# A change to a kernel

A Trainium2 kernel in Tile for eight cores. Each change is traced through the code before it is run; then its result is given, and at the end why.

## The reference

~~~python
import numpy as np
import jax
import jax.numpy as jnp
def _softmax(x, axis=-1):
    return jax.nn.softmax(x, axis=axis)
def _gelu(x):
    return jax.nn.gelu(x, approximate=True)
def _silu(x):
    return jax.nn.silu(x)
def _sigmoid(x):
    return jax.nn.sigmoid(x)
def _layernorm(x, axis=-1, eps=1e-05):
    m = jnp.mean(x, axis=axis, keepdims=True)
    v = jnp.var(x, axis=axis, keepdims=True)
    return (x - m) / jnp.sqrt(v + eps)
def _scatter_add(tgt, idx, src, axis=0):
    return tgt.at[idx].add(src)
def _segment_sum(src, seg, n):
    return jax.ops.segment_sum(src, seg, n)
kernel_name = 'mk_flamingo_gated_d1_seqx_r4_35ea8f'
def setup_float32(seed: int=0):
    np.random.seed(seed)
    _w = jnp.asarray
    def _rec_inputs():
        import jax
        import jax.numpy as jnp
        _rk = jax.random.key(0)
        x = -0.000125 + 0.9999 * jax.random.normal(jax.random.fold_in(_rk, 1), (2, 512, 1024), jnp.float32)
        _lenS = 512 - jax.random.randint(jax.random.fold_in(_rk, 7), (2,), 0, max(1, 512 // 4) + 1, jnp.int32)
        _lenS2 = 1024 - jax.random.randint(jax.random.fold_in(_rk, 8), (2,), 0, max(1, 1024 // 4) + 1, jnp.int32)
        _ctx_4096P = jax.random.normal(jax.random.fold_in(_rk, 11), (2, 16, 1024), jnp.float32)
        _ctx_4096c = jax.random.dirichlet(jax.random.fold_in(_rk, 511), 0.3 * jnp.ones((16,), jnp.float32), (2, 1024))
        _ctx_4096t = jnp.einsum('bsk,bkd->bsd', _ctx_4096c, _ctx_4096P)
        _ctx_4096t = _ctx_4096t * jax.lax.rsqrt(jnp.mean(jnp.square(_ctx_4096t)) + 1e-12) * 0.953939
        ctx_4096 = -5.72187e-05 + 0.999849 * (_ctx_4096t + 0.3 * jax.random.normal(jax.random.fold_in(_rk, 611), (2, 1024, 1024), jnp.float32))
        _g = jax.random.normal(jax.random.fold_in(_rk, 9001), (2, 1), jnp.float32)
        _g = jnp.sign(_g) * jnp.maximum(jnp.abs(_g), 1.0) + (_g == 0) * 1.0
        g_xattn = _g[0]
        g_ffn = _g[1]
        return (x, ctx_4096, g_xattn, g_ffn)
    x, ctx_4096, g_xattn, g_ffn = _rec_inputs()
    def _L0_xattn_setup():
        import jax, jax.numpy as jnp
        import numpy as np
        QMIN = 0.0
        QMAX = 255.0
        def fake_quant(x, scale, zp):
            s = scale.reshape(())
            z = zp.reshape(())
            q = jnp.clip(jnp.round(x / s + z), QMIN, QMAX)
            return (q - z) * s
        key = jax.random.key(0)
        k1, k2 = jax.random.split(key)
        B, M, K, N = (4, 512, 1024, 1024)
        x1 = jax.random.normal(k1, (B, M, K), dtype=jnp.float32)
        x2 = jax.random.normal(k2, (B, K, N), dtype=jnp.float32)
        x1_scale = jnp.full((1,), 8.0 / 255.0, dtype=jnp.float32)
        x1_zp = jnp.full((1,), 128.0, dtype=jnp.float32)
        x2_scale = jnp.full((1,), 8.0 / 255.0, dtype=jnp.float32)
        x2_zp = jnp.full((1,), 128.0, dtype=jnp.float32)
        return {'x1': x1, 'x2': x2, 'x1_scale': x1_scale, 'x1_zp': x1_zp, 'x2_scale': x2_scale, 'x2_zp': x2_zp}
    _L0_xattn_all = _L0_xattn_setup()
    _L0_xattn_in = {k: v for k, v in _L0_xattn_all.items() if k in ('x1_scale', 'x1_zp', 'x2_scale', 'x2_zp')}
    del _L0_xattn_all
    def _L0_ffn_setup():
        import jax, jax.numpy as jnp
        import numpy as np
        IMAGE_START_POS = 34
        Q_START = IMAGE_START_POS + 144 + 1
        Q_END = -1
        LORA_ALPHA = 32
        LORA_RANK = 16
        SCALING = LORA_ALPHA / LORA_RANK
        key = jax.random.key(0)
        ks = jax.random.split(key, 7)
        B_, S, D, O, E, R = (4, 512, 1024, 1024, 8, LORA_RANK)
        s = 0.02
        return {'x': jax.random.normal(ks[0], (B_, S, D), jnp.float32), 'W': jax.random.normal(ks[1], (O, D), jnp.float32) * s, 'b': jax.random.normal(ks[2], (O,), jnp.float32) * s, 'A': jax.random.normal(ks[3], (E, R, D), jnp.float32) * s, 'B': jax.random.normal(ks[4], (E, O, R), jnp.float32) * s, 'router_W': jax.random.normal(ks[5], (E, D), jnp.float32) * s, 'router_b': jax.random.normal(ks[6], (E,), jnp.float32) * s}
    _L0_ffn_all = _L0_ffn_setup()
    _L0_ffn_in = {k: v for k, v in _L0_ffn_all.items() if k in ('W', 'b', 'A', 'B', 'router_W', 'router_b')}
    del _L0_ffn_all
    return {'x': x, 'ctx_4096': ctx_4096, 'g_xattn': g_xattn, 'g_ffn': g_ffn, 'L0_xattn_x1_scale': _L0_xattn_in['x1_scale'], 'L0_xattn_x1_zp': _L0_xattn_in['x1_zp'], 'L0_xattn_x2_scale': _L0_xattn_in['x2_scale'], 'L0_xattn_x2_zp': _L0_xattn_in['x2_zp'], 'L0_ffn_W': _L0_ffn_in['W'], 'L0_ffn_b': _L0_ffn_in['b'], 'L0_ffn_A': _L0_ffn_in['A'], 'L0_ffn_B': _L0_ffn_in['B'], 'L0_ffn_router_W': _L0_ffn_in['router_W'], 'L0_ffn_router_b': _L0_ffn_in['router_b']}
def reference_float32(x, ctx_4096, g_xattn, g_ffn, L0_xattn_x1_scale, L0_xattn_x1_zp, L0_xattn_x2_scale, L0_xattn_x2_zp, L0_ffn_W, L0_ffn_b, L0_ffn_A, L0_ffn_B, L0_ffn_router_W, L0_ffn_router_b):
    import jax
    import jax.numpy as jnp
    def _L0_xattn_ref(x1, x2, x1_scale, x1_zp, x2_scale, x2_zp):
        import jax, jax.numpy as jnp
        import numpy as np
        QMIN = 0.0
        QMAX = 255.0
        def fake_quant(x, scale, zp):
            s = scale.reshape(())
            z = zp.reshape(())
            q = jnp.clip(jnp.round(x / s + z), QMIN, QMAX)
            return (q - z) * s
        q1 = fake_quant(x1, x1_scale, x1_zp)
        q2 = fake_quant(x2, x2_scale, x2_zp)
        return jnp.matmul(q1, q2)
    def _L0_ffn_ref(x, W, b, A, B, router_W, router_b):
        import jax, jax.numpy as jnp
        import numpy as np
        IMAGE_START_POS = 34
        Q_START = IMAGE_START_POS + 144 + 1
        Q_END = -1
        LORA_ALPHA = 32
        LORA_RANK = 16
        SCALING = LORA_ALPHA / LORA_RANK
        x_q = x[:, Q_START:Q_END, :]
        q = x_q.mean(axis=1)
        logits = q @ router_W.T + router_b
        routing = jax.nn.softmax(logits, axis=-1)
        base = x @ W.T + b
        t = jnp.einsum('bsd,erd->bser', x, A)
        lora = jnp.einsum('bser,eor,be->bso', t, B, routing) * SCALING
        return base + lora
    x = x + jnp.tanh(g_xattn[0]) * _L0_xattn_ref(_layernorm(x, axis=-1), ctx_4096, L0_xattn_x1_scale, L0_xattn_x1_zp, L0_xattn_x2_scale, L0_xattn_x2_zp)
    x = x + jnp.tanh(g_ffn[0]) * _L0_ffn_ref(_layernorm(x, axis=-1), L0_ffn_W, L0_ffn_b, L0_ffn_A, L0_ffn_B, L0_ffn_router_W, L0_ffn_router_b)
    return x
_drawn_inputs = setup_float32
def setup_float32(seed=0):
    import zlib
    import numpy as np
    out = dict(_drawn_inputs(seed))
    spreads = {}
    factors = {'L0_ffn_b': 62.838,
     'L0_ffn_A': 8.0,
     'L0_ffn_B': 8.0,
     'L0_ffn_router_W': 8.0,
     'L0_ffn_router_b': 27.816}
    for name, (base, spread) in spreads.items():
        noise = np.random.default_rng([zlib.crc32(name.encode()), seed]).standard_normal(out[name].shape)
        drawn = base * np.exp(spread * noise) if base else spread * noise
        out[name] = jnp.asarray(drawn.astype(out[name].dtype))
    for name, factor in factors.items():
        out[name] = (out[name] * factor).astype(out[name].dtype)
    return out
def setup_inputs():
    return {k: jnp.asarray(v).astype(jnp.bfloat16) for k, v in setup_float32(0).items()}
def reference(**inputs):
    out = reference_float32(**{k: v.astype(jnp.float32) for k, v in inputs.items()})
    return jax.tree.map(lambda v: v.astype(jnp.bfloat16), out)
~~~

## The kernel

This version passes the check below.

~~~python
from concourse import mybir, bass
from concourse.libnrt import logical_to_physical_core_id, get_dma_mask_from_physical, PhysicalAddress
ET = mybir.EngineType
ALU = mybir.AluOpType
AF = mybir.ActivationFunctionType
BF = mybir.dt.bfloat16
HF = mybir.dt.float16
F32 = mybir.dt.float32
AX = mybir.AxisListType
def input_shard_spec():
    return {
        "x": ("core_a", ("core_b", "hbm"), None),
        "ctx_4096": ("core_a", None, "hbm"),
        "L0_ffn_W": (("hbm", "core_a", "core_b"), None),
        "L0_ffn_b": ("hbm",),
        "L0_ffn_B": (None, "hbm", None),
    }
class Arm:
    def __init__(self, arm):
        base = arm.logical - arm.logical % 8
        self.me = arm.logical % 8
        self.phys = [logical_to_physical_core_id(base + r) for r in range(8)]
        self.pas = [PhysicalAddress.from_phys(p) for p in self.phys]
    def mask(self, a, b):
        return get_dma_mask_from_physical(self.phys[a], self.phys[b])
    def send(self, cc, dst, src, sem, r, mask=None, **kw):
        m = self.mask(self.me, r) if mask is None else mask
        cc.remote_dma(dst, src, remote_sem=sem, pid=self.pas[r].pnc, routing_id=self.pas[r].rid, dma_engine_mask=m, **kw)
    def send8(self, cc, dst, src, sem, r, **kw):
        far = 0
        for o in (2, 4, 6):
            m = self.mask(self.me, self.me ^ o)
            if bin(m).count("1") <= 8:
                far |= m
        m = self.mask(self.me, r)
        if bin(m).count("1") > 8 and bin(m & ~far).count("1") >= 8:
            m &= ~far
        m = sum([1 << i for i in range(16) if m >> i & 1][:8])
        self.send(cc, dst, src, sem, r, mask=m, **kw)
    def eng(self, a, b):
        return bin(self.mask(a, b)).count("1")
def kernel(tc, ins, outs):
    nc = tc.nc
    x, ctx, W, Am, Bm = ins["x"], ins["ctx_4096"], ins["L0_ffn_W"], ins["L0_ffn_A"], ins["L0_ffn_B"]
    rW, rb, fb = ins["L0_ffn_router_W"], ins["L0_ffn_router_b"], ins["L0_ffn_b"]
    out = outs[0]
    V, S, G, P = nc.vector, nc.scalar, nc.gpsimd, nc.tensor
    with tc.sbuf_pool(name="sb", bufs=1) as sb, \
            tc.psum_pool(name="pacc", bufs=3) as pacc, \
            tc.psum_pool(name="ptp", bufs=4) as ptp, \
            tc.psum_pool(name="psm", bufs=1) as psm:
        x_sb = sb.tile([128, 2, 512], BF, name="x_sb")
        c_sb = sb.tile([128, 8, 512], BF, name="c_sb")
        w_sb = sb.tile([128, 1024], BF, name="w_sb")
        a_sb = sb.tile([128, 1024], BF, name="a_sb")
        b_sb = sb.tile([128, 8, 4, 16], BF, name="b_sb")
        rw_sb = sb.tile([8, 1024], BF, name="rw_sb")
        fb_sb = sb.tile([128, 512], BF, name="fb_sb")
        sc16 = sb.tile([128, 6], BF, name="sc16")
        rb16 = sb.tile([128, 8], BF, name="rb16")
        cv = ctx[0, :, :].rearrange("(k p) n -> p k n", p=128)
        def bc(k, n):
            return ins[k][:].rearrange("(o k) -> o k", o=1).to_broadcast([128, n])
        def sld(eng, i, k):
            eng.dma_start(out=sc16[:, i:i + 1], in_=bc(k, 1))
        def T(shape, dt, name):
            return sb.tile(shape, dt, name=name)
        ones_b = T([128, 128], BF, "ones_b")
        idf, idb = T([128, 128], HF, "idf"), T([128, 128], BF, "idb")
        ones = T([128, 512], HF, "ones")
        tmp1 = T([128, 512], F32, "tmp1")
        ind, mk, nhalf = T([128, 8], F32, "ind"), T([128, 2, 2, 2], F32, "mk"), T([128, 2], F32, "nhalf")
        xo, qTo, qTm = T([128, 512], BF, "xo"), T([128, 8, 128], HF, "qTo"), T([128, 8, 128], HF, "qTm")
        st, stm, stt = T([128, 3, 2], F32, "st"), T([128, 2, 2], F32, "stm"), T([128, 2, 2], F32, "stt")
        yTm, tTm = T([128, 2, 4, 128], BF, "yTm"), T([128, 2, 128], BF, "tTm")
        nwm = T([128, 1], F32, "nwm")
        wTo = T([128, 2, 512], BF, "wTo")
        wc, wjk = T([128, 1024], BF, "wc"), T([128, 1024], BF, "wjk")
        ac, asum, nam = T([128, 512], BF, "ac"), T([128, 1], F32, "asum"), T([128, 1], F32, "nam")
        rwr = T([128, 8, 8], BF, "rwr")
        ajk = T([128, 1024], BF, "ajk")
        lg, lgm, rv, ov = T([128, 8], F32, "lg"), T([128, 4, 8], F32, "lgm"), T([128, 2, 4, 2, 512], BF, "rv"), T([128, 2, 512], BF, "ov")
        sc, th, inv2, zb = T([128, 6], F32, "sc"), T([128, 2], F32, "th"), T([128, 1], F32, "inv2"), T([128, 2], F32, "zb")
        nzb, gs, ncz, s1q, s12 = T([128, 1], F32, "nzb"), T([128, 1], F32, "gs"), T([128, 1], F32, "ncz"), T([128, 2], F32, "s1q"), T([128, 1], F32, "s12")
        st1, mv, vs, aa = T([128, 12], F32, "st1"), T([128, 2], F32, "mv"), T([128, 1], F32, "vs"), T([128, 1], F32, "aa")
        nm1, bb, q1 = T([128, 1], F32, "nm1"), T([128, 1], F32, "bb"), T([128, 1024], HF, "q1")
        wT, qc = T([128, 2, 4, 4, 128], BF, "wT"), T([128, 8, 512], HF, "qc")
        xp, corr = T([128, 2, 512], F32, "xp"), T([128, 2], F32, "corr")
        x2, sqj, yTo = T([128, 2, 512], BF, "x2"), T([128, 512], BF, "sqj"), T([128, 2, 4, 128], BF, "yTo")
        aT, bT, b2, rwT = T([128, 4, 128], BF, "aT"), T([128, 512], BF, "bT"), T([128, 4, 128], BF, "b2"), T([128, 4, 8], BF, "rwT")
        ssq, va, rlm = T([128, 2], F32, "ssq"), T([128, 2], F32, "va"), T([128, 2, 8], F32, "rlm")
        rstd, R8, mks = T([128, 2], F32, "rstd"), T([128, 2, 8], HF, "R8"), T([128, 2], F32, "mks")
        tTo, tTs0, tTs = T([128, 2, 128], BF, "tTo"), T([128, 2, 128], BF, "tTs0"), T([128, 2, 128], BF, "tTs")
        fbt, x2b, thr = T([128, 512], BF, "fbt"), T([128, 2, 512], BF, "x2b"), T([128, 2], F32, "thr")
        ls, nmx, ex, sm1 = T([128, 8], F32, "ls"), T([128, 1], F32, "nmx"), T([128, 8], F32, "ex"), T([128, 1], F32, "sm1")
        ri, exs, rsel, dm = T([128, 1], F32, "ri"), T([128, 8], F32, "exs"), T([128, 1], F32, "rsel"), T([128, 1], F32, "dm")
        def f2(ap):
            return ap.rearrange("p a b -> p (a b)")
        with tc.manual_schedule():
            nc.sync.dma_start(out=x_sb[:, 0, :], in_=x[0, :, 0:512])
            nc.sync.dma_start(out=x_sb[:, 1, :], in_=x[0, :, 512:1024])
            V.memset(dm[:], 0.0)
            S.activation(out=dm[:], in_=dm[:], func=AF.Tanh)
            V.memset(ones[:], 1.0)
            G.memset(ones_b[:], 1.0)
            sld(nc.sync, 0, "L0_xattn_x1_scale")
            sld(nc.sync, 2, "L0_xattn_x2_scale")
            nc.sync.dma_start(out=c_sb[:, 0:2, :], in_=cv[:, 0:2, :])
            sld(nc.sync, 3, "L0_xattn_x2_zp")
            sld(nc.sync, 1, "L0_xattn_x1_zp")
            nc.sync.dma_start(out=c_sb[:, 2:4, :], in_=cv[:, 2:4, :])
            nc.sync.dma_start(out=c_sb[:, 4:6, :], in_=cv[:, 4:6, :])
            nc.sync.dma_start(out=c_sb[:, 6:8, :], in_=cv[:, 6:8, :])
            sld(nc.sync, 4, "g_xattn")
            sld(nc.sync, 5, "g_ffn")
            nc.sync.dma_start(out=rw_sb[:], in_=rW[:, :])
            nc.sync.dma_start(out=a_sb[:], in_=Am[:, :, :].rearrange("e r d -> (e r) d"))
            nc.sync.dma_start(out=b_sb[:].rearrange("p e j r -> p e (j r)"), in_=Bm[:, :, :].rearrange("e (p j) r -> p e (j r)", j=4))
            nc.sync.dma_start(out=fb_sb[:], in_=bc("L0_ffn_b", 512))
            nc.sync.dma_start(out=rb16[:], in_=bc("L0_ffn_router_b", 8))
            pid_a = nc.scalar.partition_id()
            pid_v = nc.vector.partition_id()
            G.dma_start(out=w_sb[:], in_=W[:, :])
            G.memset(idf[:], 0.0)
            G.affine_select(out=idf[:], in_=idf[:], compare_op=ALU.not_equal, fill=1.0, base=0, pattern=[[-1, 128]], channel_multiplier=1)
            V.tensor_copy(out=idb[:], in_=idf[:])
            G.memset(nhalf[:], -0.5)
            G.memset(ind[:], 2.0)
            G.affine_select(out=ind[:], in_=ind[:], compare_op=ALU.is_ge, fill=0.0, base=0, pattern=[[-16, 8]], channel_multiplier=1)
            G.affine_select(out=ind[:], in_=ind[:], compare_op=ALU.is_ge, fill=0.0, base=15, pattern=[[16, 8]], channel_multiplier=-1)
            with tc.collective(replica_groups=[list(range(8))], shared_outs=[wT[:], xo[:], qTm[:], stm[:], lgm[:], yTm[:], tTm[:], rv[:]], sems=19) as cc:
                s_x, s_q, s_st, s_y, s_t, s_l, s_o, s_w, s_lw = cc.sems[0], cc.sems[1], cc.sems[2], cc.sems[3:5], cc.sems[5], cc.sems[6], cc.sems[7:15], cc.sems[15:17], cc.sems[17]
                s_lg = cc.sems[18]
                def sends(f):
                    for arm in tc.SwitchCoreId([ET.Pool], n=128):
                        f(Arm(arm))
                sm = psm.tile([128, 512], F32, name="sm")
                def warm(n):
                    for i in range(n):
                        P.matmul(out=sm[:, 384:512], lhsT=ones[:, 0:128], rhs=ones[:, 0:128], start=True, stop=True)
                warm(54)
                V.bn_stats(out=st1[:, 0:6], in_=x_sb[:, 0, :])
                V.bn_stats(out=st1[:, 6:12], in_=x_sb[:, 1, :])
                G.tensor_tensor(out=s1q[:, 0:1], in0=sc16[:, 0:1], in1=sc16[:, 0:1], op=ALU.mult)
                G.tensor_scalar(out=s1q[:, 1:2], in0=s1q[:, 0:1], scalar1=1e-5, scalar2=None, op0=ALU.mult)
                V.bn_aggr(out=mv[:], in_=st1[:])
                V.reciprocal(out=inv2[:], in_=sc16[:, 2:3])
                V.tensor_scalar(out=nm1[:], in0=mv[:, 0:1], scalar1=-1.0, scalar2=None, op0=ALU.mult)
                V.tensor_scalar(out=vs[:], in0=mv[:, 1:2], scalar1=s1q[:, 0:1], scalar2=s1q[:, 1:2], op0=ALU.mult, op1=ALU.add)
                V.tensor_scalar(out=zb[:, 1:2], in0=sc16[:, 3:4], scalar1=1024.0, scalar2=None, op0=ALU.add)
                G.tensor_tensor(out=aa[:], in0=vs[:], in1=nhalf[:, 0:1], op=ALU.pow)
                V.tensor_scalar(out=zb[:, 0:1], in0=sc16[:, 1:2], scalar1=1024.0, scalar2=None, op0=ALU.add)
                S.activation(out=wjk[:], in_=w_sb[:], func=AF.Copy, scale=-1.0 / 1024, accum_out=nwm[:])
                def c1(eng, k):
                    if eng is S:
                        S.activation(out=qc[:, k:k + 2, :], in_=c_sb[:, k:k + 2, :], func=AF.Identity, bias=zb[:, 1:2], scale=inv2[:])
                    else:
                        V.tensor_scalar(out=qc[:, k:k + 2, :], in0=c_sb[:, k:k + 2, :], scalar1=inv2[:], scalar2=zb[:, 1:2], op0=ALU.mult, op1=ALU.add)
                def c2(k):
                    V.tensor_scalar(out=qc[:, k:k + 2, :], in0=qc[:, k:k + 2, :], scalar1=1024.0, scalar2=1279.0, op0=ALU.max, op1=ALU.min)
                c1(S, 0)
                G.tensor_tensor(out=s12[:], in0=sc16[:, 0:1], in1=sc16[:, 2:3], op=ALU.mult)
                G.tensor_scalar(out=nzb[:], in0=zb[:, 0:1], scalar1=-1.0, scalar2=None, op0=ALU.mult)
                G.tensor_scalar(out=ncz[:], in0=s12[:], scalar1=zb[:, 1:2], scalar2=-1.0, op0=ALU.mult, op1=ALU.mult)
                G.memset(mk[:], 1.0 / 332.0)
                for t in range(2):
                    sg, b0 = (128, 0) if t == 0 else (-128, 128)
                    m4 = mk[:, :, :, t]
                    G.affine_select(out=m4, in_=m4, compare_op=ALU.is_ge, fill=0.0, base=b0 - 179, pattern=[[256, 2], [sg, 2]], channel_multiplier=1)
                    G.affine_select(out=m4, in_=m4, compare_op=ALU.is_ge, fill=0.0, base=510 - b0, pattern=[[-256, 2], [-sg, 2]], channel_multiplier=-1)
                V.tensor_scalar(out=wc[:], in0=w_sb[:], scalar1=nwm[:], scalar2=None, op0=ALU.add)
                tpw = ptp.tile([128, 8, 128], BF, name="tp")
                for k in range(8):
                    P.transpose(out=tpw[:, k, :], in_=wc[:, k * 128:(k + 1) * 128], identity=idb[:])
                tph = []
                hs = [slice(i * 512, (i + 1) * 512) for i in range(2)]
                V.scalar_tensor_tensor(out=bb[:], in0=nm1[:], scalar=aa[:], in1=zb[:, 0:1], op0=ALU.mult, op1=ALU.add)
                V.tensor_scalar(out=q1[:], in0=f2(x_sb[:]), scalar1=aa[:], scalar2=bb[:], op0=ALU.mult, op1=ALU.add)
                for i in range(2):
                    V.tensor_scalar(out=q1[:, hs[i]], in0=q1[:, hs[i]], scalar1=1024.0, scalar2=1279.0, op0=ALU.max, op1=ALU.min)
                    tp = ptp.tile([128, 8, 128], HF, name="tp")
                    for k in range(4):
                        P.transpose(out=tp[:, k, :], in_=q1[:, (4 * i + k) * 128:(4 * i + k + 1) * 128], identity=idf[:])
                    tph.append(tp)
                c1(S, 2)
                c2(0)
                V.tensor_scalar(out=qTo[:, 0:4, :], in0=tph[0][:, 0:4, :], scalar1=zb[:, 0:1], scalar2=None, op0=ALU.subtract)
                S.activation(out=qTo[:, 4:8, :], in_=tph[1][:, 0:4, :], func=AF.Identity, bias=nzb[:])
                S.activation(out=th[:], in_=sc16[:, 4:6], func=AF.Tanh)
                S.activation(out=gs[:], in_=th[:, 0:1], func=AF.Copy, scale=s12[:])
                for i in range(2):
                    off = (pid_a % 2) * 4 if i == 0 else 4 - (pid_a % 2) * 4
                    S.activation(out=wTo[:, i, :], in_=f2(tpw[:, bass.ds(off, 4), :]), func=AF.Copy)
                def q_send(A):
                    A.send(cc, f2(qTm[:]), f2(qTo[:]), s_q, A.me ^ 1, local_sem=s_l)
                    for i, d in ((0, 6), (0, 2), (1, 6), (1, 2), (0, 4), (1, 4)):
                        A.send8(cc, wT[:, i, A.me // 2, :, :].rearrange("p k n -> p (k n)"), wTo[:, i, :], s_w[i], A.me ^ d, local_sem=s_lw)
                    A.send(cc, xo[:], x_sb[:, 1 - A.me % 2, :], s_x, A.me ^ 1, local_sem=s_l)
                    cc.wait_inc(s_l, 32, acquire_for_writing=[qTo[:], x_sb[:]])
                    cc.wait_inc(s_lw, 24, acquire_for_writing=[wTo[:]])
                    for i in range(2):
                        G.tensor_copy(out=wT[:, i, A.me // 2, :, :].rearrange("p k n -> p (k n)"), in_=wTo[:, i, :])
                sends(q_send)
                S.activation(out=ajk[:], in_=a_sb[:], func=AF.Copy, scale=-1.0 / 1024, accum_out=nam[:])
                c2(2)
                c1(V, 4)
                c2(4)
                for k in (6, 7):
                    V.tensor_scalar(out=qc[:, k, :], in0=c_sb[:, k, :], scalar1=inv2[:], scalar2=zb[:, 1:2], op0=ALU.mult, op1=ALU.add)
                for k in (6, 7):
                    V.tensor_scalar(out=qc[:, k, :], in0=qc[:, k, :], scalar1=1024.0, scalar2=1279.0, op0=ALU.max, op1=ALU.min)
                hv = pid_v % 2
                acc = [pacc.tile([128, 512], F32, name="acc") for _ in range(2)]
                def g1_rows(t, qT):
                    for k in range(8):
                        P.matmul(out=sm[:, t:t + 1], lhsT=qT[:, k, :], rhs=ones[:, 0:1], start=(k == 0), stop=(k == 7))
                    V.tensor_scalar(out=corr[:, t:t + 1], in0=sm[:, t:t + 1], scalar1=th[:, 0:1], scalar2=ncz[:], op0=ALU.mult, op1=ALU.mult)
                    xs = xo[:]
                    if t == 0:
                        xs = x_sb[:, bass.ds(hv, 1), :].rearrange("p o n -> p (o n)")
                    V.tensor_scalar(out=xp[:, t, :], in0=xs, scalar1=corr[:, t:t + 1], scalar2=None, op0=ALU.add)
                def g1(t, qT, ks):
                    for k in ks:
                        P.matmul(out=acc[t][:], lhsT=qT[:, k, :], rhs=qc[:, k, :], start=(k == 0), stop=(k == 7))
                G.tensor_copy(out=b2[:].rearrange("p j (e r) -> p e j r", r=16), in_=b_sb[:])
                def x2_ev(t):
                    V.scalar_tensor_tensor(out=x2[:, t, :], in0=acc[t][:], scalar=gs[:], in1=xp[:, t, :], op0=ALU.mult, op1=ALU.add, accum_out=st[:, t, 0:1])
                def x2_sq(t):
                    S.activation(out=sqj[:], in_=x2[:, t, :], func=AF.Square, accum_out=st[:, t, 1:2])
                def x2_tr(t):
                    tp = ptp.tile([128, 8, 128], BF, name="tp")
                    for c in range(4):
                        P.transpose(out=tp[:, c, :], in_=x2[:, t, c * 128:(c + 1) * 128], identity=idb[:])
                    return tp
                def x2_send(t):
                    def f(A):
                        if t:
                            A.send(cc, f2(stm[:]), f2(st[:, 1:3, :]), s_st, A.me ^ 1, local_sem=s_l)
                            cc.wait_inc(s_l, 16, acquire_for_writing=[st[:, 1:3, :]])
                        A.send(cc, f2(yTm[:, 1 - t, :, :]), f2(yTo[:, t, :, :]), s_y[1 - t], A.me ^ 1, local_sem=s_l)
                        cc.wait_inc(s_l, 16, acquire_for_writing=[yTo[:, t, :, :]])
                    sends(f)
                def lg_send(A):
                    left, tr = 0xffff, []
                    for d in (2, 3, 1):
                        r = A.me ^ d
                        m = A.mask(A.me, r) & left
                        m = sum(b for b in [b for b in (1 << i for i in range(16)) if m & b][:4])
                        left &= ~m
                        tr.append(bass.RemoteDMATransfer(dma_engine_mask=m, src=lg[:], dsts=[bass.Dst(lgm[:, d - 1, :], rid=A.pas[r].rid, pnc=A.pas[r].pnc, write_sem=s_lg.sem)]))
                    cc.remote_dma_fused(tr, local_sem=s_l)
                    A.send(cc, f2(tTm[:]), f2(tTo[:]), s_t, A.me ^ 1, local_sem=s_l)
                    cc.wait_inc(s_l, 28, acquire_for_writing=[lg[:], tTo[:]], block_collective=True)
                acc2 = [None, None]
                def g2(t, yT, i, start):
                    for c in range(4):
                        P.matmul(out=acc2[t][:], lhsT=yT[:, t, c, :], rhs=wT[:, i, :, c, :], start=(start and c == 0), stop=False)
                g1(0, qTo, range(0, 4))
                g1_rows(0, qTo)
                g1(0, qTo, range(4, 6))
                tpr = ptp.tile([128, 8, 128], BF, name="tp")
                for c in range(8):
                    P.transpose(out=tpr[:, 0, c * 8:(c + 1) * 8], in_=rw_sb[:, c * 128:(c + 1) * 128], identity=idb[0:8, 0:8])
                S.activation(out=f2(rwr[:]), in_=tpr[:, 0, 0:64], func=AF.Copy)
                g1(0, qTo, range(6, 8))
                V.tensor_scalar(out=ac[:], in0=a_sb[:, bass.ds(hv * 512, 512)], scalar1=nam[:], scalar2=None, op0=ALU.add)
                x2_ev(0)
                V.tensor_scalar(out=mks[:], in0=mk[:].rearrange("p a b t -> p (a b) t")[:, bass.ds(pid_v % 4, 1), :].rearrange("p o t -> p (o t)"), scalar1=-32.0, scalar2=None, op0=ALU.mult)
                cc.wait_inc(s_q, 16, acquire=[qTm[:]])
                cc.wait_inc(s_x, 16, acquire=[xo[:]])
                g1(1, qTm, range(0, 4))
                g1_rows(1, qTm)
                x2_sq(0)
                S.activation(out=st[:, 2, :], in_=st[:, 0, :], func=AF.Copy)
                g1(1, qTm, range(4, 8))
                x2_ev(1)
                tpx0 = x2_tr(0)
                for c in range(8):
                    P.matmul(out=sm[:, 40:48], lhsT=ones_b[:, 0:128], rhs=rwr[:, c, :], start=(c == 0), stop=(c == 7))
                V.scalar_tensor_tensor(out=rwT[:], in0=sm[:, 40:48].rearrange("p (o e) -> p o e", o=1).to_broadcast([128, 4, 8]), scalar=-1.0 / 1024, in1=rwr[:, bass.ds(hv * 4, 4), :], op0=ALU.mult, op1=ALU.add)
                tpa = ptp.tile([128, 8, 128], BF, name="tp")
                for k in range(4):
                    P.transpose(out=tpa[:, k, :], in_=ac[:, k * 128:(k + 1) * 128], identity=idb[:])
                tpb = ptp.tile([128, 8, 128], BF, name="tp")
                for j in range(4):
                    P.transpose(out=tpb[:, j, :], in_=b2[:, j, :], identity=idb[:])
                S.activation(out=yTo[:, 0, :, :], in_=tpx0[:, 0:4, :], func=AF.Copy)
                x2_send(0)
                V.tensor_copy(out=aT[:], in_=tpa[:, 0:4, :])
                tpx1 = x2_tr(1)
                x2_sq(1)
                V.tensor_copy(out=yTo[:, 1, :, :], in_=tpx1[:, 0:4, :])
                x2_send(1)
                acc2[0] = pacc.tile([128, 512], F32, name="acc")
                acc2[1] = pacc.tile([128, 512], F32, name="acc")
                cc.wait_inc(s_w[0], 24, acquire=[wT[:, 0, :, :, :]])
                cc.wait_inc(s_w[1], 24, acquire=[wT[:, 1, :, :, :]])
                def g2c(t, yT, i, c, start=False):
                    P.matmul(out=acc2[t][:], lhsT=yT[:, t, c, :], rhs=wT[:, i, :, c, :], start=start, stop=False)
                def rl(t):
                    for c in range(4):
                        P.matmul(out=sm[:, 16 + t * 8:24 + t * 8], lhsT=yTo[:, t, c, :], rhs=rwT[:, c, :], start=(c == 0), stop=(c == 3))
                rl(0)
                for c in range(2):
                    g2c(0, yTo, 0, c, c == 0)
                rl(1)
                S.activation(out=fbt[:], in_=fb_sb[:], func=AF.Copy, scale=th[:, 1:2])
                pt = ptp.tile([128, 512], F32, name="tp")
                for c in range(4):
                    P.matmul(out=pt[:, 0:256], lhsT=aT[:, c, :], rhs=yTo[:, :, c, :], start=(c == 0), stop=(c == 3))
                for c in range(2, 4):
                    g2c(0, yTo, 0, c)
                S.activation(out=f2(tTo[:]), in_=pt[:, 0:256], func=AF.Copy)
                S.activation(out=bT[:].rearrange("q (p j) -> q j p", j=4), in_=tpb[:, 0:4, :], func=AF.Copy)
                cc.wait_inc(s_st, 16, acquire=[stm[:]])
                V.tensor_tensor(out=stt[:], in0=st[:, 0:2, :], in1=stm[:], op=ALU.add)
                V.scalar_tensor_tensor(out=ssq[:], in0=stt[:, :, 0], scalar=-1.0 / 1024, in1=stt[:, :, 0], op0=ALU.mult, op1=ALU.mult)
                V.scalar_tensor_tensor(out=va[:], in0=stt[:, :, 1], scalar=1024 * 1e-5, in1=ssq[:], op0=ALU.add, op1=ALU.add)
                G.tensor_tensor(out=rstd[:], in0=va[:], in1=nhalf[:], op=ALU.pow)
                def b8(v):
                    return v.rearrange("p (k o) -> p k o", o=1).to_broadcast([128, 2, 8])
                V.tensor_tensor(out=rlm[:], in0=sm[:, 16:32].rearrange("p (t e) -> p t e", e=8), in1=b8(mks[:]), op=ALU.mult)
                V.tensor_tensor(out=x2b[:, 0, :], in0=x2[:, 0, :], in1=fbt[:], op=ALU.add)
                V.tensor_tensor(out=R8[:], in0=rlm[:], in1=b8(rstd[:]), op=ALU.mult)
                V.tensor_scalar(out=thr[:], in0=rstd[:], scalar1=th[:, 1:2], scalar2=32.0, op0=ALU.mult, op1=ALU.mult)
                for c in range(4):
                    g2c(1, yTo, 0, c, c == 0)
                    if c == 1:
                        for k in range(2):
                            P.matmul(out=sm[:, 32:40], lhsT=ones[:, 0:128], rhs=R8[:, k, :], start=(k == 0), stop=(k == 1))
                V.tensor_copy(out=lg[:], in_=sm[:, 32:40])
                V.tensor_tensor(out=lgm[:, 3, :], in0=lg[:], in1=rb16[:], op=ALU.subtract)
                V.tensor_tensor(out=x2b[:, 1, :], in0=x2[:, 1, :], in1=fbt[:], op=ALU.add)
                sends(lg_send)
                cc.wait_inc(s_y[0], 16, acquire=[yTm[:, 0, :, :]])
                g2(0, yTm, 1, False)
                cc.wait_inc(s_y[1], 16, acquire=[yTm[:, 1, :, :]])
                g2(1, yTm, 1, False)
                cc.wait_inc(s_t, 16, acquire=[tTm[:]])
                cc.wait_inc(s_lg, 12, acquire=[lgm[:]])
                V.tensor_reduce(out=ls[:], in_=lgm[:].rearrange("p s e -> p e s"), axis=AX.X, op=ALU.add)
                V.tensor_reduce(out=nmx[:], in_=ls[:], axis=AX.X, op=ALU.min)
                S.activation(out=ex[:], in_=ls[:], func=AF.Exp, bias=nmx[:], scale=-1.0, accum_out=sm1[:])
                for t in range(2):
                    V.tensor_tensor(out=tTs0[:, t, :], in0=tTo[:, t, :], in1=tTm[:, 1 - t, :], op=ALU.add)
                V.scalar_tensor_tensor(out=exs[:], in0=ex[:], scalar=1.0, in1=ind[:], op0=ALU.mult, op1=ALU.mult, accum_out=rsel[:])
                V.reciprocal(out=ri[:], in_=sm1[:])
                V.tensor_scalar(out=tTs[:], in0=tTs0[:], scalar1=rsel[:], scalar2=ri[:], op0=ALU.mult, op1=ALU.mult)
                def o_send(A):
                    cc.wait_inc(s_lw, 24, acquire_for_writing=[wTo[:]], block_collective=True)
                    if A.me != 0:
                        for t in range(2):
                            p, i = A.me // 2, (A.me % 2) ^ t
                            A.send(cc, rv[:, t, p, i, :], ov[:, t, :], s_o[t * 4 + p], 0)
                for t in range(2):
                    P.matmul(out=acc2[t][:], lhsT=tTs[:, t, :], rhs=bT[:], start=False, stop=True)
                for t in range(2):
                    V.scalar_tensor_tensor(out=ov[:, t, :], in0=acc2[t][:], scalar=thr[:, t:t + 1], in1=x2b[:, t, :], op0=ALU.mult, op1=ALU.add)
                sends(o_send)
                for arm in tc.SwitchCoreId([ET.Pool, ET.SP], n=256):
                    A = Arm(arm)
                    if A.me == 0:
                        def own(t):
                            o1 = (131072 if t else 0)
                            nc.sync.dma_start(out=bass.AP(out, o1, [[1024, 128], [1, 512]]), in_=ov[:, t, :])
                        own(0)
                        for t, p in ((9, 0), (0, 0), (1, 0), (0, 2), (0, 1), (0, 3), (1, 2), (1, 1), (1, 3)):
                            if t == 9:
                                own(1)
                                continue
                            n = sum(A.eng(r, 0) for r in (2 * p, 2 * p + 1) if r)
                            o0 = p * 262144 + t * 512
                            o1 = 131072 + (512 if t == 0 else -512)
                            if p == 0:
                                cc.wait_inc(s_o[t * 4 + p], n, acquire=[rv[:, t, 0, 1 - t, :]])
                                nc.sync.dma_start(out=bass.AP(out, 512 if t else 131584, [[1024, 128], [1, 512]]), in_=rv[:, t, 0, 1 - t, :])
                                continue
                            cc.wait_inc(s_o[t * 4 + p], n, acquire=[rv[:, t, p, :, :]])
                            if p:
                                for i in range(2):
                                    nc.sync.dma_start(out=bass.AP(out, o0 + i * o1, [[1024, 128], [1, 512]]), in_=rv[:, t, p, i, :])
~~~

## The check

Each version is built for the chip and then run in the instruction-level simulator with its race detector on. The run must end, and the outputs must be finite and agree with the reference within bounds. A version can fail by a data race, a semaphore race, a deadlock, NaN or inf, wrong values, a read of memory that it has not written, or a refusal by the build. The simulator fills memory that was never written with NaN and refuses most reads of bytes that still belong to an earlier tile. Tile gives a tile its slot at its first write; tiles of one tag take their slots in the order in which the code first writes them, while other ready work may be reordered; a deadlock over slots is found when the kernel is built.

## Change 1, to the kernel above

~~~diff
--- before.py
+++ after.py
@@ -77,7 +77,7 @@
         wTo = T([128, 2, 512], BF, "wTo")
         wc, wjk = T([128, 1024], BF, "wc"), T([128, 1024], BF, "wjk")
         ac, asum, nam = T([128, 512], BF, "ac"), T([128, 1], F32, "asum"), T([128, 1], F32, "nam")
-        rwr = T([128, 8, 8], BF, "rwr")
+        rwc, rjk, nrm = T([8, 512], BF, "rwc"), T([8, 1024], BF, "rjk"), T([8, 1], F32, "nrm")
         ajk = T([128, 1024], BF, "ajk")
         lg, lgm, rv, ov = T([128, 8], F32, "lg"), T([128, 4, 8], F32, "lgm"), T([128, 2, 4, 2, 512], BF, "rv"), T([128, 2, 512], BF, "ov")
         sc, th, inv2, zb = T([128, 6], F32, "sc"), T([128, 2], F32, "th"), T([128, 1], F32, "inv2"), T([128, 2], F32, "zb")
@@ -128,9 +128,9 @@
             G.memset(ind[:], 2.0)
             G.affine_select(out=ind[:], in_=ind[:], compare_op=ALU.is_ge, fill=0.0, base=0, pattern=[[-16, 8]], channel_multiplier=1)
             G.affine_select(out=ind[:], in_=ind[:], compare_op=ALU.is_ge, fill=0.0, base=15, pattern=[[16, 8]], channel_multiplier=-1)
-            with tc.collective(replica_groups=[list(range(8))], shared_outs=[wT[:], xo[:], qTm[:], stm[:], lgm[:], yTm[:], tTm[:], rv[:]], sems=19) as cc:
-                s_x, s_q, s_st, s_y, s_t, s_l, s_o, s_w, s_lw = cc.sems[0], cc.sems[1], cc.sems[2], cc.sems[3:5], cc.sems[5], cc.sems[6], cc.sems[7:15], cc.sems[15:17], cc.sems[17]
-                s_lg = cc.sems[18]
+            with tc.collective(replica_groups=[list(range(8))], shared_outs=[wT[:], xo[:], qTm[:], stm[:], lgm[:], yTm[:], tTm[:], rv[:]], sems=25) as cc:
+                s_x, s_q, s_st, s_y, s_t, s_l, s_o, s_w, s_lw = cc.sems[0], cc.sems[1], cc.sems[2], cc.sems[3:5], cc.sems[5], cc.sems[6], cc.sems[11:25], cc.sems[7:9], cc.sems[9]
+                s_lg = cc.sems[10]
                 def sends(f):
                     for arm in tc.SwitchCoreId([ET.Pool], n=128):
                         f(Arm(arm))
@@ -162,12 +162,6 @@
                 G.tensor_tensor(out=s12[:], in0=sc16[:, 0:1], in1=sc16[:, 2:3], op=ALU.mult)
                 G.tensor_scalar(out=nzb[:], in0=zb[:, 0:1], scalar1=-1.0, scalar2=None, op0=ALU.mult)
                 G.tensor_scalar(out=ncz[:], in0=s12[:], scalar1=zb[:, 1:2], scalar2=-1.0, op0=ALU.mult, op1=ALU.mult)
-                G.memset(mk[:], 1.0 / 332.0)
-                for t in range(2):
-                    sg, b0 = (128, 0) if t == 0 else (-128, 128)
-                    m4 = mk[:, :, :, t]
-                    G.affine_select(out=m4, in_=m4, compare_op=ALU.is_ge, fill=0.0, base=b0 - 179, pattern=[[256, 2], [sg, 2]], channel_multiplier=1)
-                    G.affine_select(out=m4, in_=m4, compare_op=ALU.is_ge, fill=0.0, base=510 - b0, pattern=[[-256, 2], [-sg, 2]], channel_multiplier=-1)
                 V.tensor_scalar(out=wc[:], in0=w_sb[:], scalar1=nwm[:], scalar2=None, op0=ALU.add)
                 tpw = ptp.tile([128, 8, 128], BF, name="tp")
                 for k in range(8):
@@ -187,28 +181,47 @@
                 V.tensor_scalar(out=qTo[:, 0:4, :], in0=tph[0][:, 0:4, :], scalar1=zb[:, 0:1], scalar2=None, op0=ALU.subtract)
                 S.activation(out=qTo[:, 4:8, :], in_=tph[1][:, 0:4, :], func=AF.Identity, bias=nzb[:])
                 S.activation(out=th[:], in_=sc16[:, 4:6], func=AF.Tanh)
-                S.activation(out=gs[:], in_=th[:, 0:1], func=AF.Copy, scale=s12[:])
                 for i in range(2):
                     off = (pid_a % 2) * 4 if i == 0 else 4 - (pid_a % 2) * 4
                     S.activation(out=wTo[:, i, :], in_=f2(tpw[:, bass.ds(off, 4), :]), func=AF.Copy)
+                G.tensor_scalar(out=qc[:, 5, :], in0=c_sb[:, 5, :], scalar1=inv2[:], scalar2=zb[:, 1:2], op0=ALU.mult, op1=ALU.add)
+                G.tensor_scalar(out=qc[:, 5, :], in0=qc[:, 5, :], scalar1=1024.0, scalar2=1279.0, op0=ALU.max, op1=ALU.min)
                 def q_send(A):
                     A.send(cc, f2(qTm[:]), f2(qTo[:]), s_q, A.me ^ 1, local_sem=s_l)
-                    for i, d in ((0, 6), (0, 2), (1, 6), (1, 2), (0, 4), (1, 4)):
+                    for i, d in ((0, 6), (0, 2), (0, 0), (1, 6), (1, 2), (0, 4), (1, 4)):
+                        if not d:
+                            A.send(cc, xo[:], x_sb[:, 1 - A.me % 2, :], s_x, A.me ^ 1, local_sem=s_l)
+                            continue
                         A.send8(cc, wT[:, i, A.me // 2, :, :].rearrange("p k n -> p (k n)"), wTo[:, i, :], s_w[i], A.me ^ d, local_sem=s_lw)
-                    A.send(cc, xo[:], x_sb[:, 1 - A.me % 2, :], s_x, A.me ^ 1, local_sem=s_l)
                     cc.wait_inc(s_l, 32, acquire_for_writing=[qTo[:], x_sb[:]])
                     cc.wait_inc(s_lw, 24, acquire_for_writing=[wTo[:]])
+                sends(q_send)
+                G.tensor_tensor(out=gs[:], in0=th[:, 0:1], in1=s12[:], op=ALU.mult)
+                def w_own(A):
                     for i in range(2):
                         G.tensor_copy(out=wT[:, i, A.me // 2, :, :].rearrange("p k n -> p (k n)"), in_=wTo[:, i, :])
-                sends(q_send)
+                sends(w_own)
+                G.memset(mk[:], 1.0 / 332.0)
+                for t in range(2):
+                    sg, b0 = (128, 0) if t == 0 else (-128, 128)
+                    m4 = mk[:, :, :, t]
+                    G.affine_select(out=m4, in_=m4, compare_op=ALU.is_ge, fill=0.0, base=b0 - 179, pattern=[[256, 2], [sg, 2]], channel_multiplier=1)
+                    G.affine_select(out=m4, in_=m4, compare_op=ALU.is_ge, fill=0.0, base=510 - b0, pattern=[[-256, 2], [-sg, 2]], channel_multiplier=-1)
+                S.activation(out=rjk[:], in_=rw_sb[:], func=AF.Copy, scale=-1.0 / 1024, accum_out=nrm[:])
+                S.activation(out=rwc[:], in_=rw_sb[:, bass.ds((pid_a % 2) * 512, 512)], func=AF.Identity, bias=nrm[:])
                 S.activation(out=ajk[:], in_=a_sb[:], func=AF.Copy, scale=-1.0 / 1024, accum_out=nam[:])
                 c2(2)
-                c1(V, 4)
-                c2(4)
-                for k in (6, 7):
-                    V.tensor_scalar(out=qc[:, k, :], in0=c_sb[:, k, :], scalar1=inv2[:], scalar2=zb[:, 1:2], op0=ALU.mult, op1=ALU.add)
-                for k in (6, 7):
-                    V.tensor_scalar(out=qc[:, k, :], in0=qc[:, k, :], scalar1=1024.0, scalar2=1279.0, op0=ALU.max, op1=ALU.min)
+                def cq(eng, k, i):
+                    if i == 0:
+                        eng.tensor_scalar(out=qc[:, k, :], in0=c_sb[:, k, :], scalar1=inv2[:], scalar2=zb[:, 1:2], op0=ALU.mult, op1=ALU.add)
+                    else:
+                        eng.tensor_scalar(out=qc[:, k, :], in0=qc[:, k, :], scalar1=1024.0, scalar2=1279.0, op0=ALU.max, op1=ALU.min)
+                cq(V, 4, 0)
+                cq(V, 6, 0)
+                cq(V, 4, 1)
+                cq(V, 6, 1)
+                cq(V, 7, 0)
+                cq(V, 7, 1)
                 hv = pid_v % 2
                 acc = [pacc.tile([128, 512], F32, name="acc") for _ in range(2)]
                 def g1_rows(t, qT):
@@ -221,7 +234,7 @@
                     V.tensor_scalar(out=xp[:, t, :], in0=xs, scalar1=corr[:, t:t + 1], scalar2=None, op0=ALU.add)
                 def g1(t, qT, ks):
                     for k in ks:
-                        P.matmul(out=acc[t][:], lhsT=qT[:, k, :], rhs=qc[:, k, :], start=(k == 0), stop=(k == 7))
+                        P.matmul(out=acc[t][:], lhsT=qT[:, k, :], rhs=qc[:, k, :], start=(k == 0), stop=(k == (7 if t else 5)))
                 G.tensor_copy(out=b2[:].rearrange("p j (e r) -> p e j r", r=16), in_=b_sb[:])
                 def x2_ev(t):
                     V.scalar_tensor_tensor(out=x2[:, t, :], in0=acc[t][:], scalar=gs[:], in1=xp[:, t, :], op0=ALU.mult, op1=ALU.add, accum_out=st[:, t, 0:1])
@@ -257,15 +270,10 @@
                         P.matmul(out=acc2[t][:], lhsT=yT[:, t, c, :], rhs=wT[:, i, :, c, :], start=(start and c == 0), stop=False)
                 g1(0, qTo, range(0, 4))
                 g1_rows(0, qTo)
-                g1(0, qTo, range(4, 6))
-                tpr = ptp.tile([128, 8, 128], BF, name="tp")
-                for c in range(8):
-                    P.transpose(out=tpr[:, 0, c * 8:(c + 1) * 8], in_=rw_sb[:, c * 128:(c + 1) * 128], identity=idb[0:8, 0:8])
-                S.activation(out=f2(rwr[:]), in_=tpr[:, 0, 0:64], func=AF.Copy)
-                g1(0, qTo, range(6, 8))
+                g1(0, qTo, (4,))
+                g1(0, qTo, (6, 7, 5))
                 V.tensor_scalar(out=ac[:], in0=a_sb[:, bass.ds(hv * 512, 512)], scalar1=nam[:], scalar2=None, op0=ALU.add)
                 x2_ev(0)
-                V.tensor_scalar(out=mks[:], in0=mk[:].rearrange("p a b t -> p (a b) t")[:, bass.ds(pid_v % 4, 1), :].rearrange("p o t -> p (o t)"), scalar1=-32.0, scalar2=None, op0=ALU.mult)
                 cc.wait_inc(s_q, 16, acquire=[qTm[:]])
                 cc.wait_inc(s_x, 16, acquire=[xo[:]])
                 g1(1, qTm, range(0, 4))
@@ -275,9 +283,10 @@
                 g1(1, qTm, range(4, 8))
                 x2_ev(1)
                 tpx0 = x2_tr(0)
-                for c in range(8):
-                    P.matmul(out=sm[:, 40:48], lhsT=ones_b[:, 0:128], rhs=rwr[:, c, :], start=(c == 0), stop=(c == 7))
-                V.scalar_tensor_tensor(out=rwT[:], in0=sm[:, 40:48].rearrange("p (o e) -> p o e", o=1).to_broadcast([128, 4, 8]), scalar=-1.0 / 1024, in1=rwr[:, bass.ds(hv * 4, 4), :], op0=ALU.mult, op1=ALU.add)
+                tpr = ptp.tile([128, 8, 128], BF, name="tp")
+                for c in range(4):
+                    P.transpose(out=tpr[:, 0, c * 8:(c + 1) * 8], in_=rwc[:, c * 128:(c + 1) * 128], identity=idb[0:8, 0:8])
+                V.tensor_copy(out=f2(rwT[:]), in_=tpr[:, 0, 0:32])
                 tpa = ptp.tile([128, 8, 128], BF, name="tp")
                 for k in range(4):
                     P.transpose(out=tpa[:, k, :], in_=ac[:, k * 128:(k + 1) * 128], identity=idb[:])
@@ -319,6 +328,7 @@
                 G.tensor_tensor(out=rstd[:], in0=va[:], in1=nhalf[:], op=ALU.pow)
                 def b8(v):
                     return v.rearrange("p (k o) -> p k o", o=1).to_broadcast([128, 2, 8])
+                V.tensor_scalar(out=mks[:], in0=mk[:].rearrange("p a b t -> p (a b) t")[:, bass.ds(pid_v % 4, 1), :].rearrange("p o t -> p (o t)"), scalar1=-32.0, scalar2=None, op0=ALU.mult)
                 V.tensor_tensor(out=rlm[:], in0=sm[:, 16:32].rearrange("p (t e) -> p t e", e=8), in1=b8(mks[:]), op=ALU.mult)
                 V.tensor_tensor(out=x2b[:, 0, :], in0=x2[:, 0, :], in1=fbt[:], op=ALU.add)
                 V.tensor_tensor(out=R8[:], in0=rlm[:], in1=b8(rstd[:]), op=ALU.mult)
@@ -350,8 +360,8 @@
                     cc.wait_inc(s_lw, 24, acquire_for_writing=[wTo[:]], block_collective=True)
                     if A.me != 0:
                         for t in range(2):
-                            p, i = A.me // 2, (A.me % 2) ^ t
-                            A.send(cc, rv[:, t, p, i, :], ov[:, t, :], s_o[t * 4 + p], 0)
+                            A.send(cc, rv[:, t, A.me // 2, (A.me % 2) ^ t, :], ov[:, t, :], s_o[2 * (A.me - 1) + t], 0, local_sem=s_l)
+                        cc.wait_inc(s_l, 2 * A.eng(A.me, 0), acquire_for_writing=[ov[:]], block_collective=True)
                 for t in range(2):
                     P.matmul(out=acc2[t][:], lhsT=tTs[:, t, :], rhs=bT[:], start=False, stop=True)
                 for t in range(2):
@@ -364,18 +374,29 @@
                             o1 = (131072 if t else 0)
                             nc.sync.dma_start(out=bass.AP(out, o1, [[1024, 128], [1, 512]]), in_=ov[:, t, :])
                         own(0)
-                        for t, p in ((9, 0), (0, 0), (1, 0), (0, 2), (0, 1), (0, 3), (1, 2), (1, 1), (1, 3)):
-                            if t == 9:
-                                own(1)
-                                continue
-                            n = sum(A.eng(r, 0) for r in (2 * p, 2 * p + 1) if r)
-                            o0 = p * 262144 + t * 512
-                            o1 = 131072 + (512 if t == 0 else -512)
-                            if p == 0:
-                                cc.wait_inc(s_o[t * 4 + p], n, acquire=[rv[:, t, 0, 1 - t, :]])
-                                nc.sync.dma_start(out=bass.AP(out, 512 if t else 131584, [[1024, 128], [1, 512]]), in_=rv[:, t, 0, 1 - t, :])
-                                continue
-                            cc.wait_inc(s_o[t * 4 + p], n, acquire=[rv[:, t, p, :, :]])
-                            if p:
-                                for i in range(2):
-                                    nc.sync.dma_start(out=bass.AP(out, o0 + i * o1, [[1024, 128], [1, 512]]), in_=rv[:, t, p, i, :])
+                        def row(r, t):
+                            return r // 2, (r % 2) ^ t
+                        def got(r, t):
+                            p, i = row(r, t)
+                            cc.wait_inc(s_o[2 * (r - 1) + t], A.eng(r, 0), acquire=[rv[:, t, p, i, :]])
+                        def one(r, t):
+                            p, i = row(r, t)
+                            got(r, t)
+                            nc.sync.dma_start(out=bass.AP(out, (2 * p + i) * 131072 + t * 512, [[1024, 128], [1, 512]]), in_=rv[:, t, p, i, :])
+                        def both(r):
+                            p, i = row(r, 0)
+                            got(r, 0)
+                            got(r ^ 1, 1)
+                            nc.sync.dma_start(out=bass.AP(out, (2 * p + i) * 131072, [[1024, 128], [512, 2], [1, 512]]), in_=rv[:, :, p, i, :])
+                        own(1)
+                        one(1, 0)
+                        one(2, 0)
+                        one(4, 0)
+                        one(1, 1)
+                        both(5)
+                        one(6, 0)
+                        both(3)
+                        one(5, 1)
+                        both(7)
+                        one(3, 1)
+                        one(7, 1)
~~~

### Trace

1. The hunks, in order.
- `rwr` goes. `rwc` [8,512], `rjk` [8,1024] and `nrm` [8,1] arrive, about 3 KiB per partition.
- `sems` goes 19 to 25: `s_w` = 7:9, `s_lw` = 9, `s_lg` = 10, `s_o` = 11:25.
- The `mk` build moves after `q_send`.
- `gs` moves from Scalar to GpSimd. GpSimd makes `qc[:, 5, :]`. The `xo` send moves earlier. The own `wT` copy becomes `w_own`.
- Scalar makes `nrm` and `rwc`. Vector converts blocks 4, 6, 7 through `cq`.
- `g1` with t = 0 stops at k = 5, and its order is 0-3, 4, 6, 7, 5.
- The old `tpr` transposes and the `sm[:, 40:48]` group go. A new `tpr` stands after `tpx0`.
- `mks` moves down to just before `rlm`.
- `o_send` uses one semaphore per (core, t) and adds a local wait on `s_l`.
- Core 0's store loop is rewritten with `row`, `got`, `one`, `both`.

2. Semaphore indices. 0, 1, 2, 3:5, 5, 6, 7:9, 9, 10, 11:25 are disjoint and fill 25. `s_o[2 * (A.me - 1) + t]` runs from 0 (core 1, t = 0) through 7 (core 4, t = 1) to 13 (core 7, t = 1), which fits the 14 of 11:25.

3. `q_send`. The tuple (0, 0) has d = 0, sends `xo` and continues, leaving six `send8` calls. Each masks 8 engines, so `s_lw` gets 48: 24 waited here and 24 in `o_send`. Each `s_w[i]` gets three arrivals of 8 = 24, matching its wait. `s_l` gets 16 + 16 = 32, matching its wait. `w_own` copies `wTo` into `wT` slot `A.me // 2`; incoming sends to this core come from d = 2, 4, 6, so they land in other slots. No clash.

4. Block 5 of `qc`. GpSimd reads `c_sb`, `inv2`, `zb`, all SBUF, with `[P,1]` fp32 scalars, and writes fp16 with the same affine and clip as Vector. `c2(0)` and `c2(2)` cover 0-3; `cq` covers 4, 6 and 7. All eight blocks are written before their matmuls. For t = 0 the first matmul is k = 0 with start and the last is k = 5 with stop. For t = 1, k runs 0 to 7 and stops at 7. Both groups hold.

5. `gs`. It is `th[:, 0:1]` times `s12`, on GpSimd, both [128,1]. Its only reader, `x2_ev`, comes later in the code. The same product as before.

6. Router weights. Does `rwc` still mean centred weights? `nrm` = -sum/1024 per expert row, and `rwc` = the 512-column half picked by `pid_a % 2`, plus `nrm`. Four [8,128] transposes give [128,8] each at `tpr[:, 0, c*8:(c+1)*8]`, filling columns 0-31, and `f2(rwT)` has 32 columns. That equals the old centred `rwT`, apart from bf16 rounding. The writer of `rw_sb` is the earlier sync DMA. The removed `sm[:, 40:48]` leaves no reader behind.

7. Tag `tp`, four slots. First writes: `tpw`, two `tph`, `tpx0`, then `tpr` takes a `tph` slot, freed by a `qTo` eviction. `tpa` and `tpb` take the other `tph` slot and `tpw`'s, freed by the other `qTo` eviction and the `wTo` copies. `tpx1` takes `tpx0`'s after the `yTo[:, 0]` copy, and `pt` takes `tpr`'s after the `rwT` copy. Each release is earlier in the code, so there is no slot cycle.

8. `mk` is built on GpSimd after `w_own`, and `mks` reads it on Vector before `rlm`. GpSimd's waits ahead of it need nothing that a peer does behind `mk`, so no peer cycle arises.

9. `o_send`. Two sends add `2 * A.eng(A.me, 0)` to `s_l`, which is exactly what is waited. Earlier `s_l` amounts, 32, 16, 32 and 28, are each consumed in full. `got` waits `A.eng(r, 0)`, the engine count of the sender's `mask(r, 0)`. Calls for t = 0: cores 1, 2, 4, 5, 6, 3, 7. Calls for t = 1: core 1, then core 4 (in `both(5)`), 2 (in `both(3)`), 5, 6 (in `both(7)`), 3, 7. Every semaphore is awaited once.

10. Do the new store addresses put each piece in the right columns? A core computes column half `me % 2`: for t = 0 the rows are its own and `xs = x_sb[:, bass.ds(hv, 1), :]` with `hv = pid_v % 2`; for t = 1 they are its neighbour's rows, same half. So the right column is `(r % 2) * 512`. With i = (r % 2) ^ t, that is (i ^ t) * 512.

11. The old code agrees: for p = 0, t = 0 it stored `rv[:, 0, 0, 1, :]` at 131584 = 131072 + 512. For other p, `o1 = 131072 + (512 if t == 0 else -512)` puts i = 1, t = 0 at column 512 and i = 1, t = 1 at column 0.

12. The new `one` uses column `t * 512`. By hand:
- `one(1, 0)`: p = 0, i = 1, offset 131072 + 0. It should be 131584.
- `one(2, 0)`: p = 1, i = 0, offset 262144. Right.
- `one(1, 1)`: p = 0, i = 0, offset 512. Right.
- `both(5)`: p = 2, i = 1, offset 5 * 131072, with t = 0 at column 0 and t = 1 at column 512. Core 5's half is 512 and core 4's is 0, so the halves are swapped. `both(3)` and `both(7)` do the same in blocks 3 and 7.
- `one(7, 1)`: p = 3, i = 0, offset 6 * 131072 + 512. Right.

13. Row block 1 is worse than swapped. `own(1)` stores core 0's piece at 131072, and `one(1, 0)` stores over it at the same place. Does anything reach 131584, row block 1, columns 512-1023? `own(0)` is at 0, `one(1, 1)` at 512, every other call is at 262144 or above. Nothing writes those 128 x 512 elements of `out`.

14. Is the double store a race? Both are sync DMAs to one DRAM range. The Trainium skill's DMA page gives no order between two DMAs on a queue without a semaphore wait, but Tile tracks write-after-write on accessed tensors and inserts that wait, so an ordered overwrite is expected.

15. Weighing. On every schedule row block 1's right half stays unwritten and row blocks 1, 3, 5, 7 hold misplaced columns. Never-written memory is NaN-filled, so the finiteness test on the output is expected to fail before the value comparison. Wrong finite values come next in likelihood, should the output buffer begin otherwise, and a race on the doubled range after that. The forecast is NaN in the output.

Verdict before the run: it produces NaN or inf (chance of passing: 2 in 100).

### Result

The version gave wrong values.

~~~text
AssertionError: relative error 9.656565e-01 > 2e-2
assert 0.9656565249683191 < 0.02
~~~

## Trying a fix

Steps 10 to 13 found the fault: columns chosen by t instead of r % 2. Twelve half blocks swapped, one overwritten and one left unwritten, taken as zero, give sqrt(15/16) = 0.968, close to 0.9657 against 0.02. Indexing rv by r % 2 keeps the single store in both.

~~~diff
--- before.py
+++ after.py
@@ -361,5 +361,5 @@
                     if A.me != 0:
                         for t in range(2):
-                            A.send(cc, rv[:, t, A.me // 2, (A.me % 2) ^ t, :], ov[:, t, :], s_o[2 * (A.me - 1) + t], 0, local_sem=s_l)
+                            A.send(cc, rv[:, A.me % 2, A.me // 2, (A.me % 2) ^ t, :], ov[:, t, :], s_o[2 * (A.me - 1) + t], 0, local_sem=s_l)
                         cc.wait_inc(s_l, 2 * A.eng(A.me, 0), acquire_for_writing=[ov[:]], block_collective=True)
                 for t in range(2):
@@ -379,9 +379,9 @@
                         def got(r, t):
                             p, i = row(r, t)
-                            cc.wait_inc(s_o[2 * (r - 1) + t], A.eng(r, 0), acquire=[rv[:, t, p, i, :]])
+                            cc.wait_inc(s_o[2 * (r - 1) + t], A.eng(r, 0), acquire=[rv[:, r % 2, p, i, :]])
                         def one(r, t):
                             p, i = row(r, t)
                             got(r, t)
-                            nc.sync.dma_start(out=bass.AP(out, (2 * p + i) * 131072 + t * 512, [[1024, 128], [1, 512]]), in_=rv[:, t, p, i, :])
+                            nc.sync.dma_start(out=bass.AP(out, (2 * p + i) * 131072 + (r % 2) * 512, [[1024, 128], [1, 512]]), in_=rv[:, r % 2, p, i, :])
                         def both(r):
                             p, i = row(r, 0)
~~~

All sixteen half blocks of out are now written once: one(1, 0) reaches 131584, and both(3), both(5) and both(7) read the even core's half first. Sender and receiver name the same slice, each slice has one sender, and no count or space total changes. The old error matches the misplaced pieces almost fully. What remains is a small numeric error from the bf16 rounding of rwc, hidden so far, which should fit the 0.02 bound. Chance of passing: 93 in 100.

The patched version passed the check.

The finite relative error is gone and the patched version agrees within the 0.02 bound (not run on a chip). It cures the fault and gives up neither the per-core semaphores nor the single store in `both`. "Twelve half blocks swapped" is false: six were, in row blocks 3, 5 and 7. Twelve is their share of the fifteen in sqrt(15/16). The patch changes only the `rv` slices and the store columns, so the run bears out that the layout made the old error, down to a remainder under 0.02. The sum sqrt(15/16) is still an estimate, since it takes unlike pieces as uncorrelated and of equal size. Nor is the rounding of `rwc` the only error that remains: the kernel rounds to bf16 and fp16 in many other places, and the run gives no size for any of them. No hunk of the change was tested alone.

## Why change 1 failed

The deciding rule is the kernel's own layout. For t = 0 a core computes its own rows and for t = 1 its neighbour's, row `(r % 2) ^ t`, always in column half `r % 2`. A column of `t * 512` agrees with that only where i = 0. Before the change `131072 + (512 if t == 0 else -512)` and the two constants for p = 0 kept it. The addresses are fixed in the program, so a chip would also store the wrong data (not run).

The trace in hindsight. Steps 10 to 13 found the real cause, and their offsets recount correctly. Step 15 chose the wrong symptom. It took "Never-written memory is NaN-filled" to cover the output tensor and ranked NaN ahead of "wrong finite values". The message is a finite relative error, so that reading of the check's sentence disagrees with the run. How `out` begins is not printed. What the printed code made certain was step 12's swap in three whole row blocks, whatever the unwritten half holds. That deserved the first rank over a symptom resting on the initial state of one half block.

Step 8 speaks of "GpSimd's waits ahead of it". Before `mk` no `cc.wait_inc` is such a wait: one without `block_collective=True` executes nothing here. Step 3's 24 "waited here" is likewise a declaration. Neither point touches the finding. The double store of step 14 is absent from the patched version, since `one(1, 0)` there goes to 131584.

To carry over. When a gather's store loop is rewritten with one shared offset formula, work out each sender's row block and column half from what it computed, and list every offset against the whole output. Where a layout error both misplaces finite data and leaves a gap, rank the certain misplacement above a symptom that depends on how the output began.
